# A change to a kernel

A Trainium2 kernel in raw Bass. Each change is traced through the code before it is run; then its result is given, and at the end why.

## The inputs

The reference program's inputs, by name, type and shape:

~~~text
x: float32 [3125, 256]
src: int32 [100000]
dst: int32 [100000]
edge_type_8: int32 [100000]
edge_weight: float32 [100000]
node_vec: float32 [3125]
L0_gnn_W1: float32 [256, 128]
L0_gnn_b1: float32 [128]
L0_gnn_W2: float32 [128, 64]
L0_gnn_b2: float32 [64]
L0_gnn_W3: float32 [64, 128]
L0_gnn_b3: float32 [128]
L0_gnn_W4: float32 [128, 256]
L0_gnn_b4: float32 [256]
L1_gnn_gat_w: float32 [256, 256]
L1_gnn_gat_a_src: float32 [4, 64]
L1_gnn_gat_a_tgt: float32 [4, 64]
L1_gnn_gat_b: float32 [256]
L1_gnn_ln_local_g: float32 [256]
L1_gnn_ln_local_b: float32 [256]
L1_gnn_ln_global_g: float32 [256]
L1_gnn_ln_global_b: float32 [256]
L1_gnn_ln2_g: float32 [256]
L1_gnn_ln2_b: float32 [256]
L1_gnn_in_proj_w: float32 [512, 256]
L1_gnn_conv_w: float32 [256, 4]
L1_gnn_conv_b: float32 [256]
L1_gnn_x_proj_w: float32 [48, 256]
L1_gnn_dt_proj_w: float32 [256, 16]
L1_gnn_dt_proj_b: float32 [256]
L1_gnn_A_log: float32 [256, 16]
L1_gnn_D_param: float32 [256]
L1_gnn_out_proj_w: float32 [256, 256]
L1_gnn_wl: float32 [256, 256]
L1_gnn_wg: float32 [256, 256]
L1_gnn_ff1_w: float32 [512, 256]
L1_gnn_ff1_b: float32 [512]
L1_gnn_ff2_w: float32 [256, 512]
L1_gnn_ff2_b: float32 [256]
L2_gnn_weights: float32 [3, 8, 256, 256]
L2_gnn_roots: float32 [3, 256, 256]
L2_gnn_biases: float32 [3, 256]
L3_gnn_W: float32 [256, 128]
L3_gnn_attn_l: float32 [2, 64]
L3_gnn_attn_r: float32 [2, 64]
L3_gnn_gat_bias: float32 [128]
L3_gnn_lin_W: float32 [128, 256]
L3_gnn_lin_b: float32 [256]
~~~

## The kernel

This version passes the check below. Parts that the changes do not touch are left out, as marked.

~~~python
from contextlib import ExitStack
import concourse.bass as bass
from concourse import mybir
F32, BF16, F16, I32 = mybir.dt.float32, mybir.dt.bfloat16, mybir.dt.float16, mybir.dt.int32
ALU, ACT, AX = mybir.AluOpType, mybir.ActivationFunctionType, mybir.AxisListType
P = 128
N = 3125
D = 256
T = -(-N // P)
NP = T * P
E = 100000
C = -(-E // P)
CT = -(-C // P)
G_SUM = 4
PAD = NP - 1
HALF = NP // 2
REL = 8
BANK = 512
# ... lines 19 to 21 left out
J = 800
# ... lines 23 to 25 left out
PER = P // GD
# ... lines 27 to 31 left out
PIECES = 3
# ... lines 33 to 38 left out
    def __init__(self, sem, eng=None):
        self.sem, self.eng, self.n, self.i, self.per, self.base = sem, eng, 0, None, 0, 0
    def loop(self, i, per):
        self.base, self.n, self.i, self.per = self.n, 0, i, per
    def end(self, turns):
        assert self.n == self.per, (self.n, self.per)
        self.n, self.i = self.base + turns * self.per, None
# ... lines 46 to 51 left out
class Phase:
# ... lines 53 to 59 left out
    def sb(self, name, shape, dt=F32):
        return self.ctx.enter_context(self.nc.sbuf_tensor(f"{self.name}_{name}", shape, dt))
    def ps(self, name, shape, dt=F32):
        return self.ctx.enter_context(self.nc.psum_tensor(f"{self.name}_{name}", shape, dt))
    def sem(self, name):
        return self.ctx.enter_context(self.nc.semaphore(f"{self.name}_{name}"))
    def sems(self, *names):
        return [self.sem(n) for n in names]
    def pool_sems(self, g, n):
        return [g.pool_sems.pop(0) for _ in range(n)]
    def block(self):
        return self.ctx.enter_context(self.nc.Block())
# ... lines 72 to 79 left out
        block = ph.block()
# ... lines 81 to 96 left out
        def _(dve):
            dve.wait_ge(s_iota, 4)
            nc.vector.tensor_copy(g.tile_base[:, :], base[:, :]).then_inc(s_cast, 1)
            nc.vector.tensor_copy(g.lanes[:, :, :], lanes[:, :, :]).then_inc(s_cast, 1)
            nc.vector.tensor_copy(g.numbers[:, :], num[:, :]).then_inc(s_cast, 1)
            nc.vector.tensor_copy(g.group_number[:, :], off[:, :]).then_inc(s_cast, 1)
def edge_tables(nc, g, src, dst, kind):
    full = E // P
    tail = E - full * P
    R = CT - 1
    H = NG // 2
    W = CT * P
# ... lines 109 to 126 left out
        work = ph.sb("work", [1, 3, 3 * H])
        fine = ph.sb("fine", [P, 4, W], I32)
        fine16 = ph.sb("fine16", [P, W], F16)
        tiles = ph.sb("tiles", [1, 7, T])
# ... lines 131 to 135 left out
        s_fill, s_in, s_val, s_end, s_T, s_Tc, s_st, s_row, s_v, s_io, s_sp, s_fl, s_Tr, s_same = ph.sems(
            "fill", "in", "val", "end", "T", "Tc", "st", "row", "v", "io", "sp", "fl", "Tr", "same")
        block = ph.block()
        @block.gpsimd
        def _(pool):
            nc.gpsimd.memset(raw[:, :, R, :], PAD).then_inc(s_fill, 1)
            nc.gpsimd.iota(cnumi[:, :], [[1, C]], base=0, channel_multiplier=0).then_inc(s_io, 1)
            nc.gpsimd.iota(edge0i[:, 0:2, :], [[GD * H, 2], [GD, 2]], base=0, channel_multiplier=GD).then_inc(s_io, 1)
            nc.gpsimd.iota(edge0i[:, 2, :], [[GP, 2]], base=0, channel_multiplier=GP).then_inc(s_io, 1)
# ... lines 145 to 179 left out
        def _(act):
            act.wait_ge(s_T, 4)
            nc.scalar.copy(g.rows[:, :], psum[2][:, 0:W]).then_inc(s_Tr, 1)
# ... lines 183 to 279 left out
    first, count, shared, after = (eng.snap(r) for r in table)
# ... lines 281 to 285 left out
def adjacency(nc, g):
    with Phase(nc, "adj") as ph:
# ... lines 288 to 293 left out
        strip = [ph.sb(f"strip{u}", [P, T, P], BF16) for u in range(2)]
# ... lines 295 to 297 left out
        acc = [ph.ps(f"acc{k}", [P, BANK]) for k in range(4)]
# ... lines 299 to 301 left out
        s_io, s_num, s_mine, s_hot, s_used, s_sum, s_copied, s_strip, s_tp, s_miss, s_post, s_v, s_m, s_mt = ph.sems(
# ... lines 303 to 308 left out
        block = ph.block()
        def tiles(eng, step):
# ... lines 311 to 315 left out
        def _(dve):
# ... lines 317 to 321 left out
            done = dve.alloc_register("visits")
            dve.reg_mov(done, 0)
            slot_of = lambda a, slot: a[:, bass.ds(slot, 1)]
            with dve.Fori(0, T, 1) as t:
                dve.reg_load(table, g.groups[0:1, bass.ds(t, 1), :, :].rearrange("o t k q -> o (t k q)"))
                for k in range(PER):
                    first, count = group_of(nc, dve, table, k)
# ... lines 329 to 358 left out
        def _(pool):
            nc.gpsimd.iota(numi[:, :, :], [[1, W16], [0, 2]], base=1, channel_multiplier=0).then_inc(s_io, 1)
        @block.tensor
        def _(pe):
            pe.sem_inc(s_used, RING)
            table = [pe.alloc_register(f"group{k}") for k in range(2 * PER)]
            done = pe.alloc_register("visits")
# ... lines 366 to 369 left out
            def group(n, k):
                _, count = group_of(nc, pe, table, k)
# ... lines 372 to 479 left out
        self.s_st = ph.sem("st")
# ... lines 481 to 486 left out
def first_counts(nc, g, firsts):
    whole, below = firsts.whole, firsts.below
    with Phase(nc, "cnt") as ph:
# ... lines 490 to 495 left out
        acc = [ph.ps(f"acc{k}", [P, BANK]) for k in range(4)]
        rem = [ph.ps(f"rem{k}", [P, BANK]) for k in range(2)]
        s_io, s_num, s_mine, s_hot, s_used, s_sum, s_whole, s_rem, s_below = ph.sems(
            "io", "num", "mine", "hot", "used", "sum", "whole", "rem", "below")
        full = [ph.sb(f"full{u}", [P, W16]) for u in range(2)]
        tiles = NP0 // PER
        block = ph.block()
        @block.vector
        def _(dve):
# ... lines 505 to 509 left out
            done = dve.alloc_register("fine_visits")
            dve.reg_mov(done, 0)
            slot_of = lambda a, slot: a[:, bass.ds(slot, 1)]
            with dve.Fori(0, tiles, 1) as t:
                dve.reg_load(table, g.fine_groups[0:1, bass.ds(t, 1), :, :].rearrange("o t k q -> o (t k q)"))
                for k in range(PER):
                    first, count = group_of(nc, dve, table, k)
# ... lines 517 to 533 left out
        def _(pool):
            nc.gpsimd.iota(numi[:, :, :], [[1, W16], [0, 2]], base=1, channel_multiplier=0).then_inc(s_io, 1)
        @block.tensor
        def _(pe):
# ... lines 538 to 541 left out
            done = pe.alloc_register("fine_visits")
# ... lines 543 to 550 left out
            def group(n, k):
                _, count = group_of(nc, pe, table, k)
# ... lines 553 to 577 left out
        def _(act):
# ... lines 579 to 588 left out
            def rest(n, k):
# ... lines 590 to 604 left out
class Weights:
    def __init__(self, nc, name, ph, g, loads, turns=()):
# ... lines 607 to 614 left out
        self.s_raw, self.s_t, self.s_c, self.s_in = ph.sems(f"{name}_wraw", f"{name}_wt", f"{name}_wc", f"{name}_win")
# ... lines 616 to 618 left out
        for (w, _), r in zip(self.turns, self.raw):
            sp.dma_start(r[:, :, :], w.rearrange("(a p) i -> p a i", p=min(P, w.shape[0]))).then_inc(self.s_raw, 16)
        for to, a in self.loads:
# ... lines 622 to 632 left out
    def copy(self, act):
        for b, (n, o, no, k, ni) in enumerate(self.blocks):
            act.wait_ge(self.s_t, b + 1)
            self.nc.scalar.copy(self.turns[n][1][0:ni, k // P, o:o + no], self.tp[b % 2][0:ni, 0:no]).then_inc(self.s_c, 1)
def project(nc, name, g, x, weights, width, store, scale=None, extra=None, ones_at=None):
    chunks = [(a, min(a + BANK, width)) for a in range(0, width, BANK)]
    NC = len(chunks)
    heads = ones_at or 0
    with Phase(nc, name) as ph:
# ... lines 642 to 646 left out
        s_in = ph.sems("in0", "in1")
# ... lines 648 to 650 left out
        block = ph.block()
# ... lines 652 to 657 left out
        def _(sp):
            def step(t, i, u):
# ... lines 660 to 662 left out
                sp.sem_inc(g.waited, 1)
# ... lines 664 to 690 left out
        def _(act):
            def step(t, i, u):
                act.wait_ge(s_tp, t + 3)
                nc.scalar.copy(turned[u][:, :, :].rearrange("p k n -> p (k n)"), tp[u][:, :]).then_inc(s_turn, 1)
            turns(act, step)
        @block.vector
        def _(dve):
# ... lines 698 to 701 left out
            def step(t, i, u):
                dve.wait_ge(s_st[u], i * (16 * nst))
                for n, (a, b) in enumerate(chunks):
                    dve.wait_ge(s_mm, t * NC + (n + 1))
                    if heads:
                        nc.vector.tensor_copy(res[u][:, 0:heads * 65].rearrange("p (h c) -> p h c", c=65)[:, :, 0:64],
                                              mm[n][:, 0:heads * 64].rearrange("p (h c) -> p h c", c=64))
                        nc.vector.tensor_copy(extra[:, bass.ds(t, 1), :].rearrange("p a c -> p (a c)"),
                                              mm[n][:, heads * 64:width])
                        last = nc.vector.tensor_copy(res[u][:, heads * 65:], mm[n][:, heads * 64:width])
                    elif scale is not None:
# ... lines 713 to 718 left out
        def _(pool):
            def step(t, i, u):
                pool.wait_ge(s_done, (t + 2) * NC)
                for to, out in store(t, res[u]):
                    pool.dma_start(to, out).then_inc(s_st[u], 16)
# ... lines 724 to 798 stand in the diff
        self.stats = ph.sb(f"{name}_stats", [P, T, 6])
        self.mv = ph.sb(f"{name}_mv", [P, T, 2])
        self.std, self.less, self.eps = (ph.sb(f"{name}_{n}", [P, T]) for n in ("std", "less", "eps"))
        self.s_var, self.s_std, self.s_rec, self.s_out = ph.sems(*(f"{name}_{n}" for n in ("var", "std", "rec", "out")))
    def dve(self, nc, dve, v, x, gain=None, shift=None, before=None, done=None):
        def moments(k):
            a, b = GROUPS[k]
            if before:
                before(k, a, b)
# ... lines 808 to 813 left out
        def factors(k):
# ... lines 815 to 817 left out
            nc.vector.scalar_tensor_tensor(self.less[:, a:b], self.mv[:, a:b, 0], -1.0, self.std[:, a:b], ALU.mult,
                                           ALU.mult).then_inc(self.s_rec, 1)
        def finish(k):
            a, b = GROUPS[k]
            dve.wait_ge(self.s_out, b)
            if gain is not None:
                along = lambda r: r[:, :].unsqueeze(1).to_broadcast([P, b - a, D])
                v(nc.vector.tensor_tensor(x[:, a:b, :], x[:, a:b, :], along(gain), ALU.mult))
                v(nc.vector.tensor_tensor(x[:, a:b, :], x[:, a:b, :], along(shift), ALU.add))
            if done is not None:
                dve.sem_inc(done, 1)
# ... lines 829 to 836 left out
    def act(self, nc, act, x, before=None):
        for k in range(len(GROUPS) + 1):
# ... lines 839 to 844 left out
            if k:
                act.wait_ge(self.s_rec, k)
                for t in range(*GROUPS[k - 1]):
                    nc.scalar.activation(x[:, t, :], x[:, t, :], ACT.Identity, bias=self.less[:, t:t + 1],
                                         scale=self.std[:, t:t + 1]).then_inc(self.s_out, 1)
def nodes(a):
    return a.rearrange("(t p) f -> p t f", p=P)
def row(a):
    return a.partition_broadcast(P)
def load_x(nc, g, x, x_dram, firsts):
    with Phase(nc, "loadx") as ph:
# ... lines 856 to 861 left out
        s_z, s_st, s_v, s_d = ph.sems("z", "st", "v", "d")
        s_ld, s_low, s_ind, s_sum, s_lst, s_h = ph.sems("ld", "low", "ind", "sum", "lst", "h")
        block = ph.block()
# ... lines 865 to 893 left out
        def _(act):
            trips = act.value_load(g.low_tiles[0:1, 0:1], min_val=1, max_val=T)
            with act.Fori(0, trips, 1) as i:
# ... lines 897 to 903 left out
                act.dma_start(g.strips[bass.ds(below, P), :], low[:, :, :].rearrange("p s d -> p (s d)")).then_inc(s_lst, 16)
# ... lines 905 to 907 left out
            nc.scalar.activation(g.dinv[:, :], g.dinv[:, :], ACT.Sqrt).then_inc(s_d, 1)
        @block.sync
        def _(sp):
            sp.dma_start(x_dram[0:N, :], x).then_inc(s_st, 16)
            sp.wait_ge(s_z, 1)
            sp.dma_start(x_dram[N:NP, :], none[:, :]).then_inc(s_st, 16)
            sp.wait_ge(s_st, 32)
def gcn_tensors(top):
    F = 64
    return (top.sb("w12", [P, 2, F]), top.sb("w34", [F + 1, D]), top.sb("b1w2", [P, F]), top.sb("b2r", [P, F]),
            top.sb("b4r", [P, D]))
def gcn_weights(nc, g, ready, firsts, W1, b1, W2, b2, W3, b3, W4, b4):
    F = 64
    w12, w34, b1w2, b2r, b4r = ready
    with Phase(nc, "gcnw") as ph:
# ... lines 923 to 932 left out
        s_in, s_t, s_tc, s_m, s_b = ph.sems("in", "t", "tc", "m", "b")
        block = ph.block()
        @block.sync
        def _(sp):
            for to, a in ((w1[:, :, :], W1.rearrange("(k p) n -> p k n", p=P)), (w2[:, :], W2), (w3b[0:F, :], W3),
                          (w3b[F:F + 1, :], b3.rearrange("(o n) -> o n", o=1)), (w4[:, :], W4),
                          (b1c[:, :], b1.rearrange("(n o) -> n o", o=1)), (b2r[:, :], row(b2)), (b4r[:, :], row(b4))):
                sp.dma_start(to, a).then_inc(s_in, 16)
        @block.scalar
        def _(act):
            firsts.stored(act)
# ... lines 944 to 955 left out
        def _(dve):
            dve.wait_ge(s_in, 8 * 16)
            nc.vector.tensor_copy(b1b[:, :], b1c[:, 0:1].to_broadcast([P, P]))
# ... lines 959 to 961 left out
            dve.wait_ge(s_m, 1)
            nc.vector.tensor_copy(w12[:, :, :].rearrange("p k n -> p (k n)"), mm[:, 0:P])
            nc.vector.tensor_copy(b1w2[:, :], mm[:, P:P + F])
            nc.vector.tensor_copy(w34[:, :], mm[0:F + 1, D:2 * D])
def gcn_stack(nc, g, x_dram, ranking, early, top, w12, w34, b1w2, b2r, b4r, x_out):
# ... lines 967 to 1010 stand in the diff
            turned = [ph.sb(f"turned{u}", [F + 1, 2 * P]) for u in range(2)]
            norm = Norm(ph, "n")
            tp = [ph.ps(f"tp{u}", [F + 1, BANK]) for u in range(2)]
            mm = [ph.ps(f"mm{u}", [P, BANK]) for u in range(2)]
            s_in, s_v, s_a, s_t, s_c, s_m, s_r, s_o, s_st = ph.sems("in", "v", "a", "t", "c", "m", "r", "o", "st")
# ... lines 1016 to 1019 left out
            def _(sp):
                sp.dma_start(x[:, :, :], nodes(x_dram)).then_inc(s_in, 16)
                early.load(sp)
                for k, (a, b) in enumerate(GROUPS):
                    sp.wait_ge(s_o, k + 1)
                    sp.dma_start(nodes(x_out)[:, a:b, :], x[:, a:b, :]).then_inc(s_st, 16)
# ... lines 1026 to 1028 left out
            def _(pe):
                pe.wait_ge(s_a, 1)
                for k, pr in enumerate(pairs):
                    if k > 1:
                        pe.wait_ge(s_c, k - 1)
                    for n, t in enumerate(pr):
                        last = nc.tensor.transpose(tp[k % 2][:, n * P:(n + 1) * P], a65[:, t, :], g.ident[:, :])
# ... lines 1036 to 1045 left out
            def _(act):
                def before(group):
                    low = GROUPS[group + 1][0] if 0 < group < len(GROUPS) - 1 else 0 if group == 0 else T
                    high = GROUPS[min(group + 1, len(GROUPS) - 1)][1]
                    for k, pr in enumerate(pairs):
                        if low <= pr[0] < high:
                            act.wait_ge(s_t, k + 1)
                            nc.scalar.copy(turned[k % 2][:, 0:len(pr) * P], tp[k % 2][:, 0:len(pr) * P]).then_inc(s_c, 1)
                norm.act(nc, act, x, before)
                early.copy(act)
            @block.vector
            def _(dve):
                v = Tick(s_v, dve)
                wide = g.dinv[:, :].unsqueeze(2).to_broadcast([P, T, F + 1])
                nc.vector.tensor_tensor(a65[:, :, :], a65[:, :, :], wide, ALU.mult).then_inc(s_a, 1)
                dve.wait_ge(s_in, 16)
                def before(_, a, b):
                    mine = [k for k, pr in enumerate(pairs) if a <= pr[0] < b]
                    for k in mine:
                        pr = pairs[k]
                        dve.wait_ge(s_m, k + 1)
                        nc.vector.tensor_tensor(w[:, pr[0]:pr[-1] + 1, :],
                                                mm[k % 2][:, 0:len(pr) * D].rearrange("p (t d) -> p t d", d=D),
                                                b4r[:, :].unsqueeze(1).to_broadcast([P, len(pr), D]), ALU.add).then_inc(s_r, 1)
                    dve.wait_ge(s_r, mine[-1] + 1)
                    v(nc.vector.scalar_tensor_tensor(x[:, a:b, :], w[:, a:b, :], 0.0, x[:, a:b, :], ALU.max, ALU.add))
                norm.dve(nc, dve, v, x, before=before, done=s_o)
class Ranking:
    def __init__(self, nc, g, ph, noise):
        self.nc, self.g = nc, g
        self.key = ph.sb("key", [P, NP])
        self.keyc = ph.sb("keyc", [P, T])
        self.own = ph.sb("own", [P, T])
        self.before = ph.sb("before", [P, NP], BF16)
# ... lines 1080 to 1086 stand in the diff
        whole = N // P
        with Phase(nc, "rankk") as ph:
            nrow = ph.sb("nrow", [T, P])
            krow = ph.sb("krow", [T, P])
            owni = ph.sb("owni", [P, T], I32)
            tp = ph.ps("tp", [P, BANK])
            key_dram = nc.dram_tensor("key_row", (1, NP), F32).ap()
            s_in, s_k, s_st, s_kc, s_io, s_t, s_z = ph.sems("in", "k", "st", "kc", "io", "t", "z")
            block = ph.block()
            @block.gpsimd
            def _(pool):
                nc.gpsimd.iota(owni[:, :], [[P, T]], base=-HALF, channel_multiplier=1).then_inc(s_io, 1)
            @block.sync
            def _(sp):
# ... lines 1101 to 1107 left out
                sp.dma_start(key[:, :], row(key_dram.rearrange("o n -> (o n)"))).then_inc(s_kc, 16)
                sp.wait_ge(s_kc, 16)
            @block.tensor
            def _(pe):
                nc.tensor.transpose(tp[0:T, 0:P], g.outdeg[:, :], g.ident[:, :]).then_inc(s_t, 1)
                pe.wait_ge(s_k, 1)
                nc.tensor.transpose(tp[:, P:P + T], krow[:, :], g.ident[0:T, 0:T]).then_inc(s_t, 1)
            @block.vector
            def _(dve):
                nc.vector.memset(nrow[:, :], 1e30).then_inc(s_z, 1)
                dve.wait_ge(s_in, 32)
                dve.wait_ge(s_t, 1)
                nc.vector.tensor_tensor(krow[:, :], tp[0:T, 0:P], nrow[:, :], ALU.add).then_inc(s_k, 1)
                dve.wait_ge(s_io, 1)
# ... lines 1122 to 1144 stand in the diff
    with Phase(nc, name) as ph:
        rows = [ph.sb(f"rows{k}", [13 * W, P]) for k in range(2)]
        tp = [ph.ps(f"tp{k}", [13 * W, P]) for k in range(2)]
        s_t, s_c, s_st = ph.sems("t", "c", "st")
        block = ph.block()
        @block.tensor
        def _(pe):
            for k, (a, b) in enumerate(half):
                nc.tensor.transpose(tp[k][0:(b - a) * W, :], extra[:, a:b, :].rearrange("p t c -> p (t c)"), g.ident[:, :]).then_inc(s_t, 1)
        @block.vector
        def _(dve):
            for k, (a, b) in enumerate(half):
                dve.wait_ge(s_t, k + 1)
                nc.vector.tensor_copy(rows[k][0:(b - a) * W, :], tp[k][0:(b - a) * W, :]).then_inc(s_c, 1)
        @block.sync
        def _(sp):
            for k, (a, b) in enumerate(half):
                sp.wait_ge(s_c, k + 1)
                sp.dma_start(row_dram[:, a * P:b * P].rearrange("c (t p) -> t c p", p=P), rows[k][0:(b - a) * W, :]).then_inc(s_st, 16)
            sp.wait_ge(s_st, 16 * len(half))
def attention(nc, name, g, H, pr_dram, scores, agg_dram, by_target, floor=None, side=None):
    with Phase(nc, name) as top:
# ... lines 1167 to 1171 left out
        with Phase(nc, f"{name}m") as ph:
# ... lines 1173 to 1187 left out
            def _(sp):
# ... lines 1189 to 1192 left out
                def step(t, i, u):
# ... lines 1194 to 1196 left out
                    sp.sem_inc(g.waited, 1)
# ... lines 1198 to 1203 left out
            def _(dve):
                dve.sem_inc(s_used, 2)
                def step(t, i, u):
                    dve.wait_ge(s_in[u], (i + 1) * 16)
                    dve.sem_inc(g.waited, 1)
                    for h in range(H):
                        if isinstance(t, int) and t == 0:
                            dve.wait_ge(s_row[h], 16)
                        last = nc.vector.tensor_tensor_reduce(out=junk[:, h, 0:N], in0=srow[:, h, 0:N], in1=gone[u][:, 0:N], scale=1.0,
                                                              scalar=-3e38, op0=ALU.subtract, op1=ALU.max,
                                                              accum_out=top4[:, u, h:h + 1])
# ... lines 1215 to 1240 left out
        U = 5
        HP = H // 2
        NB = NJ * HP
        with Phase(nc, f"{name}x") as ph:
# ... lines 1245 to 1256 left out
            agg = ph.sb("agg", [65, 2, J])
            acc = [[ph.ps(f"acc{k}_{h}", [65, 2, BANK]) for h in range(2)] for k in range(2)]
# ... lines 1259 to 1261 left out
            s_z, s_bent, s_e, s_w, s_used, s_sum, s_out, s_st = ph.sems("z", "bent", "e", "w", "used", "sum", "out", "st")
            s_mp, s_low = ph.sems("mp", "low")
            R = T // U
# ... lines 1265 to 1280 left out
            def _(sp):
# ... lines 1282 to 1284 left out
                if by_target:
                    for j in range(NJ):
                        at = slice(j * J, (j + 1) * J)
# ... lines 1288 to 1308 left out
            def _(dve):
                v = Tick(s_v, dve)
                if by_target:
                    for j in range(NJ):
                        at = slice(j * J, (j + 1) * J)
# ... lines 1314 to 1373 left out
            def _(act):
# ... lines 1375 to 1401 left out
                def end(i, k):
# ... lines 1403 to 1410 left out
                    at, hp = columns(act, i, k)
# ... lines 1412 to 1456 left out
def heads_to_nodes(nc, name, g, H, agg_dram, out, floor=None):
    with Phase(nc, name) as ph:
        part = [ph.sb(f"part{u}", [65, H, P]) for u in range(2)]
        den = ph.sb("den", [P, H])
        tp = [ph.ps(f"tp{u}", [P, BANK]) for u in range(2)]
        s_in = ph.sems("in0", "in1")
        s_t, s_o, s_v = ph.sems("t", "o", "v")
        block = ph.block()
# ... lines 1465 to 1510 left out
        s_z, s_in, s_m = ph.sems("z", "in", "m")
        block = ph.block()
        @block.vector
        def _(dve):
            nc.vector.memset(diag[:, :, :], 0.0).then_inc(s_z, 1)
            dve.wait_ge(s_m, 1)
            nc.vector.tensor_copy(out[:, :, H * 64:H * 66], mm[:, :].rearrange("p (k c) -> p k c", k=2))
# ... lines 1518 to 1527 left out
        def _(pe):
            pe.wait_ge(s_in, 2 * H * 16)
            for k in range(2):
                for o in range(K):
                    last = nc.tensor.matmul(mm[:, k * 2 * H:(k + 1) * 2 * H], turned[:, o, k * P:(k + 1) * P], diag[:, o, :],
                                            start=o == 0, stop=o == K - 1)
            last.then_inc(s_m, 1)
class SortedInput:
# ... lines 1536 to 1538 left out
    def beside(self, ph, block):
# ... lines 1540 to 1542 left out
        rows = buf[:, :].rearrange("p (t d) -> p t d", d=D)
# ... lines 1544 to 1612 left out
            rows = ph.sb("rows", [P, 3, D])
# ... lines 1614 to 1619 left out
            def _(pe):
                late.turn(pe)
# ... lines 1622 to 1651 left out
            def _(act):
                for k, (a, b) in enumerate(GROUPS):
                    act.wait_ge(s_a, k + 1)
                    nc.scalar.activation(w[:, a:b, :], w[:, a:b, :], ACT.Exp).then_inc(s_e, 1)
                norm.act(nc, act, h)
                late.copy(act)
def load_all(nc, name, jobs):
    with Phase(nc, name) as ph:
        s_in = ph.sem("in")
        block = ph.block()
        @block.sync
        def _(sp):
            for to, a in jobs:
                with nc.allow_non_contiguous_dma(reason="small parameters"):
                    sp.dma_start(to, a).then_inc(s_in, 16)
            sp.wait_ge(s_in, 16 * len(jobs))
# ... lines 1668 to 1670 left out
        block = ph.block()
# ... lines 1672 to 1685 left out
    def _(pe):
        for q, (n, a, b) in enumerate(todo):
            if q >= 4:
                pe.wait_ge(s_ev, q - 3)
            rows, terms = jobs[n]
            for k, (w, x) in enumerate(terms):
                last = nc.tensor.matmul(mm[q % 4][0:rows, 0:b - a], w, x[:, a:b], start=k == 0, stop=k == len(terms) - 1)
            last.then_inc(s_mm, 1)
    @block.scalar
    def _(act):
        for q, (n, a, b) in enumerate(todo):
            act.wait_ge(s_mm, q + 1)
            evict(n, a, b, mm[q % 4][0:jobs[n][0], 0:b - a]).then_inc(s_ev, 1)
class MambaWeights:
    def __init__(self, nc, g, ph, conv_w, conv_b, x_w, dt_w, dt_b, A_log, D_par, out_w):
        S, R, K = 16, 16, 4
# ... lines 1702 to 1714 left out
def mamba(nc, g, own, raw_dram, z_dram, ym_dram):
    S, R, K = 16, 16, 4
    dbc_dram = nc.dram_tensor("dbc", (R + 2 * S, NP), F32).ap()
    xc_dram = nc.dram_tensor("conv_x", (2, P, NP), F32).ap()
    with Phase(nc, "mam") as top:
# ... lines 1720 to 1741 left out
                def _(act):
                    for k in range(2):
                        act.wait_ge(s_c, k + 1)
                        nc.scalar.activation(xsT[:, k, :], xsT[:, k, :], ACT.Silu, bias=cols[:, 0, k:k + 1])
                @block.sync
                def _(sp):
                    for k in range(2):
                        if k:
                            sp.wait_ge(s_in, 16 * k)
                        sp.dma_start(raw[:, k, K - 1:], raw_dram[k]).then_inc(s_in, 16)
            with Phase(nc, "mamad") as pp:
                dbc = pp.sb("dbc", [R + 2 * S, NP])
                s_st = pp.sem("st")
                with Phase(nc, "mamae") as pq:
                    s_st = pq.sem("st")
# ... lines 1757 to 1761 left out
                    def _(sp):
                        sp.dma_start(xc_dram.rearrange("k p n -> p k n"), xsT[:, :, :]).then_inc(s_st, 16)
                        sp.wait_ge(s_st, 16)
                with Phase(nc, "mamag") as pq:
                    s_st = pq.sem("st")
# ... lines 1767 to 1771 left out
                    def _(sp):
                        sp.dma_start(dbc_dram, dbc[:, :]).then_inc(s_st, 16)
                        sp.wait_ge(s_st, 16)
# ... lines 1775 to 1778 left out
                def _(act):
                    a = Tick(s_a, act)
                    a(nc.scalar.activation(u[:, :, :], dt[:, :, :], ACT.Abs))
                    a(nc.scalar.activation(u[:, :, :], u[:, :, :], ACT.Exp, scale=-1.0))
                    act.wait_ge(s_v, 1)
                    a(nc.scalar.activation(u[:, :, :], u[:, :, :], ACT.Ln, bias=one[:, 0:1]))
                    nc.scalar.activation(A[:, :, :], A[:, :, :], ACT.Exp).then_inc(s_a, 1)
                @block.vector
                def _(dve):
                    v = Tick(s_v, dve)
                    v(nc.vector.memset(one[:, :], 1.0))
                    dve.wait_ge(s_a, 4)
                    v(nc.vector.scalar_tensor_tensor(dt[:, :, :], dt[:, :, :], 0.0, u[:, :, :], ALU.max, ALU.add))
                    v(nc.vector.tensor_tensor(u[:, :, :], dt[:, :, :], xsT[:, :, :], ALU.mult))
                    v(nc.vector.tensor_scalar(A[:, :, :], A[:, :, :], -1.0, None, ALU.mult))
        with Phase(nc, "mamb") as mid:
            yT = mid.sb("yT", [P, 2, NP])
            for ct in range(2):
                with Phase(nc, f"mamb{ct}") as ph:
                    RB, RS = 4, 3
# ... lines 1799 to 1801 left out
                    acc = ph.ps("acc", [P, 4 * BANK])
# ... lines 1803 to 1820 left out
                    def _(pool):
                        for q, (half, n) in enumerate(todo):
                            r = 2 * q
                            pool.wait_ge(s_bc[r % RB], 16 * (r // RB + 1))
                            if q >= RS:
                                pool.wait_ge(s_y, q - RS + 1)
                            nc.gpsimd.tensor_tensor(st[q % RS][:, :], u[:, ct, when(half)], bc[r % RB][:, :], ALU.mult).then_inc(s_x, 1)
# ... lines 1828 to 1879 left out
                def _(sp):
                    sp.dma_start(xc[:, :, :], xc_dram.rearrange("k p n -> p k n")).then_inc(s_in, 16)
                    sp.dma_start(z[:, :, :], z_dram.rearrange("k p n -> p k n")).then_inc(s_in, 16)
                    sp.wait_ge(s_e, len(pairs))
                    sp.dma_start(nodes(ym_dram), outv).then_inc(s_st, 16)
                    sp.wait_ge(s_st, 16)
                @block.vector
                def _(dve):
                    v = Tick(s_v, dve)
                    dve.wait_ge(s_in, 32)
                    for k in range(2):
                        v(nc.vector.scalar_tensor_tensor(yT[:, k, :], xc[:, k, :], cols[:, 2, k:k + 1], yT[:, k, :], ALU.mult, ALU.add))
                        v(nc.vector.tensor_tensor(yT[:, k, :], yT[:, k, :], z[:, k, :], ALU.mult))
                    dve.sem_inc(s_r, 1)
# ... lines 1894 to 1905 left out
                def _(act):
                    for q, pr in enumerate(pairs):
                        act.wait_ge(s_m, q + 1)
                        nc.scalar.copy(outv[:, pr[0]:pr[-1] + 1, :].rearrange("p t d -> p (t d)"), mm[q % 2][:, 0:len(pr) * D]).then_inc(s_e, 1)
# ... lines 1910 to 1924 left out
            rows = ph.sb("rows", [P, 2, D])
# ... lines 1926 to 1943 left out
            def _(pool):
                for t in range(T):
                    at = bass.IndirectOffsetOnAxis(ap=g.rank[:, t:t + 1], axis=0)
                    pool.indirect_dma_start(y[:, t, :], None, ym_dram, at).then_inc(s_m, 16)
                pool.wait_ge(s_m, 16 * T)
            @block.tensor
            def _(pe):
                early.turn(pe)
# ... lines 1952 to 1961 left out
            def _(act):
                early.copy(act)
                norm.act(nc, act, y)
# ... lines 1965 to 1977 left out
            less = ph.sb("less", [P, T])
# ... lines 1979 to 1991 left out
            def _(sp):
                beside.load(sp)
                beside.loaded(sp)
# ... lines 1995 to 2148 left out
            def _(pool):
                for j in range(T):
                    nc.gpsimd.tensor_tensor(x[:, j, :], x[:, j, :], outer[:, 1, :], ALU.add).then_inc(s_shift, 1)
                for a, b in BUNCH:
                    pool.wait_ge(s_out, b)
                    pool.dma_start(nodes(x_out)[:, a:b, :], x[:, a:b, :]).then_inc(s_st, 16)
                pool.wait_ge(s_st, 16 * len(BUNCH))
# ... lines 2156 to 2159 left out
        rows = ph.sb("rows", [P, 2, D])
        inner = Norm(ph, "a")
        outer = Norm(ph, "b")
        s_in, s_row, s_v, s_o, s_st = ph.sems("in", "row", "v", "o", "st")
        block = ph.block()
# ... lines 2165 to 2194 left out
            def _(pe):
                beside.turn(pe)
# ... lines 2197 to 2210 left out
        def _(act):
            if gain is not None:
                inner.act(nc, act, h)
            outer.act(nc, act, x)
            if beside:
                beside.copy(act)
# ... lines 2217 to 2223 left out
        own = top.sb("own", [P, T, D])
# ... lines 2225 to 2236 left out
def gather_sum(nc, name, g, table, own, final=None, then=None):
    B, R = G_SUM, SLOTS
# ... lines 2239 to 2241 left out
        rows = [ph.sb(f"rows{k}", [P, R, PIECES * D], BF16) for k in range(B)]
        at = ph.sb("at", [P, R * B], I32)
# ... lines 2244 to 2246 left out
        acc = [ph.ps(f"acc{u}", [P, BANK]) for u in range(2)]
        s_in = ph.pool_sems(g, R)
        s_landed, s_at, s_lane, s_hot, s_used, s_seen, s_sum, s_part, s_res = ph.sems(
            "landed", "at", "lane", "hot", "used", "seen", "sum", "part", "res")
# ... lines 2251 to 2287 left out
        block = ph.block()
# ... lines 2289 to 2533 left out
            def end(a):
                nc.tensor.matmul(acc[a][:, 0:1], g.zeros[:, 0:P], g.zeros[:, 0:1], start=False, stop=True).then_inc(s_sum, 1)
# ... lines 2536 to 2714 left out
    F = H * 64
    def __init__(self, nc, ph, x_dram, x_out, W, a_l, a_r):
        self.x_dram, self.x_out, self.W, self.a_l, self.a_r = x_dram, x_out, W, a_l, a_r
# ... lines 2718 to 2720 left out
    H, F, x_dram, scores, pr_dram = final.H, final.F, final.x_out, final.scores, final.pr_dram
# ... lines 2722 to 2731 left out
        part = [ph.sb(f"part{u}", [65, H, P]) for u in range(3)]
# ... lines 2733 to 2742 left out
        std, less, eps = (ph.sb(n, [P, T]) for n in ("std", "less", "eps"))
# ... lines 2744 to 2749 left out
        s_w, s_x, s_eps, s_tp, s_den, s_rcp, s_h, s_tq, s_c, s_m, s_join, s_bn, s_mv, s_std, s_inv, s_fac, s_out = ph.sems(
            "w", "x", "eps", "tp", "den", "rcp", "h", "tq", "c", "m", "join", "bn", "mv", "std", "inv", "fac", "out")
        block = ph.block()
# ... lines 2753 to 2900 left out
    first, count = (eng.snap(r) for r in (table[k], table[PER + k]))
# ... lines 2902 to 2904 left out
    return eng.snap(done, min_val=0, max_val=NG * -(-C // Q))
# ... lines 2906 to 2913 left out
        rest = [ph.sb(f"rest{n}", [P, 2, D]) for n in range(NC)]
# ... lines 2915 to 2921 left out
        s_in = ph.sems("in0", "in1")
# ... lines 2923 to 2925 left out
        block = ph.block()
# ... lines 2927 to 3034 left out
    at = t if isinstance(t, int) else act.snap(t)
# ... lines 3036 to 3059 left out
        def sb(name, shape, dt=F32):
            return ctx.enter_context(nc.sbuf_tensor(f"g_{name}", shape, dt))
# ... lines 3062 to 3065 left out
        g.zeros = sb("zeros", [P, BANK], BF16)
        g.numbers = sb("numbers", [P, NP], F16)
# ... lines 3068 to 3081 left out
        g.rows = sb("rows", [P, CT * P], I32)
# ... lines 3083 to 3085 left out
        g.ident16 = sb("ident16", [P, P], BF16)
        g.strips_before = sb("strips_before", [1, 32], I32)
        g.indeg = sb("indeg", [P, T])
        g.dinv = sb("dinv", [P, T])
        g.rank = sb("rank", [P, T], I32)
        g.adj = dram("adj", (NP, NP))
        g.strips = dram("strips", (2 * NP, NP), BF16)
# ... lines 3093 to 3097 left out
        g.waited = ctx.enter_context(nc.semaphore("waited"))
        g.pool_sems = [ctx.enter_context(nc.semaphore(f"pool_dma{n}")) for n in range(36)]
        def clear():
            free = nc.free_semaphores
            nc.all_engine_barrier(sems_to_clear=range(min(free), max(free) + 1))
        g.clear = clear
# ... lines 3104 to 3156 left out
    rest = [given(names) for names in (_GCN, _LOCAL, _SSM, _MIX, _REL, _LAST)]
# ... lines 3158 to 3161 left out
~~~

## The check

Each version is built for the chip and then run in the instruction-level simulator with its race detector on. The run must end, and the outputs must be finite and agree with the reference within bounds. A version can fail by a data race, a semaphore race, a deadlock, NaN or inf, wrong values, a read of memory that it has not written, or a refusal by the build. The simulator fills memory that was never written with NaN and refuses most reads of bytes that still belong to an earlier tile. The race detector takes semaphore waits and drains, with what follows from them, as order. Queue order serves between TensorE's matmuls and transposes, except in the row-tile case below; on another engine it does not order a compute instruction's write after an earlier compute instruction's read, whatever the distance. It also counts as data races, when nothing orders them, two engines on one PSUM bank and 32-partition quadrant, reads included; two matmuls from different row tiles of one tiling mode into one bank and quadrant; and two Pool instructions in which different Q7 cores both read or both write the same 16 partitions, the cores being counted from each operand's start partition. A wait on an engine's compute instruction covers its earlier compute instructions. Most reads of SBUF or PSUM bytes last written under another tensor's name are refused, padding included.

## Change 1, to the kernel above

~~~diff
--- before.py
+++ after.py
@@ -724,75 +724,137 @@
             turns(pool, step)
             pool.wait_ge(s_st[0], (T - T // 2) * 16 * nst)
             pool.wait_ge(s_st[1], (T // 2) * 16 * nst)
-def aggregate(nc, name, g, F, y, out, beside=None, y_dram=None):
-    U = 5
-    W = 3 * F
-    with Phase(nc, name) as ph:
+def aggregates(nc, g, ranking, y_dram, b1w2, b2r, a65):
+    U, R = 5, 4
+    F = [64, 64, 65, 65]
+    W = [3 * f for f in F]
+    with Phase(nc, "agg") as ph:
         strip = [ph.sb(f"strip{u}", [P, NP], BF16) for u in range(U)]
-        split = ph.sb("split", [P, T, W], BF16)
-        rest = ph.sb("rest", [P, T, F])
-        sums = ph.sb("sums", [P, T, W])
+        split = [ph.sb(f"split{u}", [P, T, W[-1]], BF16) for u in range(2)]
+        rest = ph.sb("rest", [P, T, F[-1]])
+        sums = ph.sb("sums", [P, T, W[-1]])
+        y = ph.sb("y", [P, T, F[-1]])
+        a64 = ph.sb("a64", [P, T, F[0]])
         acc = [ph.ps(f"acc{u}", [P, BANK]) for u in range(U)]
-        s_in = ph.sems(*(f"in{u}" for u in range(U)))
-        s_free = ph.sems(*(f"free{u}" for u in range(U)))
-        s_y, s_split, s_sum, s_out, s_v = ph.sems("y", "split", "sum", "out", "v")
-        part = lambda k: split[:, :, k * F:(k + 1) * F]
+        s_in = [ph.sems(*(f"in{n}_{u}" for u in range(U))) for n in range(R)]
+        s_free = [ph.sems(*(f"free{n}_{u}" for u in range(U))) for n in range(R)]
+        s_split, s_sum, s_out = (ph.sems(*(f"{k}{n}" for n in range(R))) for k in ("split", "sum", "out"))
+        s_y = ph.sems(*(f"y{k}" for k in range(T // U)))
+        s_v, s_bent, s_sig = ph.sems("v", "bent", "sig")
+        batch = lambda k: slice(k * U, (k + 1) * U)
         block = ph.block()
         def strips_of(eng, i):
             return (eng.value_load(g.strips_before[0:1, 1:2], min_val=1, max_val=2),
                     eng.value_load(g.strips_before[0:1, bass.ds(i, 1)], min_val=0, max_val=2 * T))
         @block.sync
         def _(sp):
-            if y_dram is not None:
-                sp.dma_start(y[:, :, :], nodes(y_dram)).then_inc(s_y, 16)
-            with sp.Fori(0, T // U, 1) as i:
-                count, before = strips_of(sp, i)
-                for u in range(U):
-                    with sp.Fori(0, count, 1) as q:
-                        a = sp.snap(q * NP + (i * (U * P) + u * P))
-                        sp.wait_ge(s_free[u], before + q + 1)
+            for k in range(T // U):
+                sp.dma_start(y[:, batch(k), 0:F[0]], nodes(y_dram)[:, batch(k), :]).then_inc(s_y[k], 16)
+            for n in range(R):
+                if n:
+                    count, _ = strips_of(sp, 0)
+                    full = sp.snap(count * (T // U) + 1)
+                    for u in range(U):
+                        sp.wait_ge(s_free[n - 1][u], full)
                         sp.sem_inc(g.waited, 1)
-                        sp.dma_start(strip[u][:, :], g.strips[bass.ds(a, P), :]).then_inc(s_in[u], 16)
+                with sp.Fori(0, T // U, 1) as i:
+                    count, before = strips_of(sp, i)
+                    for u in range(U):
+                        with sp.Fori(0, count, 1) as q:
+                            a = sp.snap(q * NP + (i * (U * P) + u * P))
+                            sp.wait_ge(s_free[n][u], before + q + 1)
+                            sp.sem_inc(g.waited, 1)
+                            sp.dma_start(strip[u][:, :], g.strips[bass.ds(a, P), :]).then_inc(s_in[n][u], 16)
         @block.tensor
         def _(pe):
-            for u in range(U):
-                pe.sem_inc(s_free[u], 1)
-            pe.sem_inc(s_out, U)
-            pe.wait_ge(s_split, 1)
-            with pe.Fori(0, T // U, 1) as i:
-                count, before = strips_of(pe, i)
+            for n in range(R):
                 for u in range(U):
-                    pe.wait_ge(s_out, i * U + (u + 1))
-                    nc.tensor.matmul(acc[u][:, 0:W], g.ident16[:, :],
-                                     split[:, bass.ds(i * U + u, 1), :].rearrange("p t w -> p (t w)"), start=True, stop=False)
-                    with pe.Fori(0, count, 1) as q:
-                        pe.wait_ge(s_in[u], (before + q) * 16 + 16)
-                        for s in range(T):
-                            last = nc.tensor.matmul(acc[u][:, 0:W], strip[u][:, s * P:(s + 1) * P], split[:, s, :],
-                                                    start=False, stop=False)
-                        last.then_inc(s_free[u], 1)
-                    nc.tensor.matmul(acc[u][:, 0:W], g.zeros[:, 0:P], g.zeros[:, 0:W], start=False, stop=True).then_inc(s_sum, 1)
+                    pe.sem_inc(s_free[n][u], 1)
+                pe.sem_inc(s_out[n], U)
+            for n in range(R):
+                parts = split[n % 2]
+                if n:
+                    pe.wait_ge(s_out[n - 1], U + T)
+                with pe.Fori(0, T // U, 1) as i:
+                    count, before = strips_of(pe, i)
+                    for u in range(U):
+                        pe.wait_ge(s_out[n], i * U + (u + 1))
+                        pe.wait_ge(s_split[n], i + 1)
+                        nc.tensor.matmul(acc[u][:, 0:W[n]], g.ident16[:, :],
+                                         parts[:, bass.ds(i * U + u, 1), 0:W[n]].rearrange("p t w -> p (t w)"), start=True, stop=False)
+                        with pe.Fori(0, count, 1) as q:
+                            pe.wait_ge(s_in[n][u], (before + q) * 16 + 16)
+                            for s in range(T):
+                                if s % U == 0:
+                                    pe.wait_ge(s_split[n], s // U + 1)
+                                last = nc.tensor.matmul(acc[u][:, 0:W[n]], strip[u][:, s * P:(s + 1) * P], parts[:, s, 0:W[n]],
+                                                        start=False, stop=False)
+                            last.then_inc(s_free[n][u], 1)
+                        nc.tensor.matmul(acc[u][:, 0:W[n]], g.zeros[:, 0:P], g.zeros[:, 0:W[n]], start=False, stop=True).then_inc(s_sum[n], 1)
         @block.scalar
         def _(act):
-            with act.Fori(0, T // U, 1) as i:
-                for u in range(U):
-                    act.wait_ge(s_sum, i * U + (u + 1))
-                    nc.scalar.copy(sums[:, bass.ds(i * U + u, 1), :].rearrange("p t w -> p (t w)"),
-                                   acc[u][:, 0:W]).then_inc(s_out, 1)
+            def bent(k):
+                act.wait_ge(s_bent, k + 1)
+                nc.scalar.activation(y[:, batch(k), 0:F[1]], a64[:, batch(k), :], ACT.Sigmoid).then_inc(s_sig, 1)
+            for n in range(R):
+                for t in range(T):
+                    act.wait_ge(s_sum[n], t + 1)
+                    nc.scalar.copy(sums[:, t, 0:W[n]], acc[t % U][:, 0:W[n]]).then_inc(s_out[n], 1)
+                    if n == 1 and t % U == U - 1 and t >= U:
+                        bent(t // U - 1)
+                if n == 1:
+                    bent(T // U - 1)
         @block.vector
         def _(dve):
             v = Tick(s_v, dve)
-            if y_dram is not None:
-                dve.wait_ge(s_y, 16)
-            v(nc.vector.tensor_copy(part(0), y[:, :, :]))
-            v(nc.vector.tensor_tensor(rest[:, :, :], y[:, :, :], part(0), ALU.subtract))
-            v(nc.vector.tensor_copy(part(1), rest[:, :, :]))
-            nc.vector.tensor_tensor(part(2), rest[:, :, :], part(1), ALU.subtract).then_inc(s_split, 1)
-            if beside:
-                beside(dve)
-            dve.wait_ge(s_out, U + T)
-            v(nc.vector.tensor_tensor(out[:, :, :], sums[:, :, 2 * F:3 * F], sums[:, :, F:2 * F], ALU.add))
-            nc.vector.tensor_tensor(out[:, :, :], out[:, :, :], sums[:, :, 0:F], ALU.add)
+            def splits(n, k):
+                at, f = batch(k), F[n]
+                part = lambda m: split[n % 2][:, at, m * f:(m + 1) * f]
+                v(nc.vector.tensor_copy(part(0), y[:, at, 0:f]))
+                v(nc.vector.tensor_tensor(rest[:, at, 0:f], y[:, at, 0:f], part(0), ALU.subtract))
+                v(nc.vector.tensor_copy(part(1), rest[:, at, 0:f]))
+                nc.vector.tensor_tensor(part(2), rest[:, at, 0:f], part(1), ALU.subtract).then_inc(s_split[n], 1)
+            def summed(n, k):
+                at, f = batch(k), F[n]
+                a = a64[:, at, :] if n < 2 else a65[:, at, :]
+                wide = lambda w: g.dinv[:, at].unsqueeze(2).to_broadcast([P, U, w])
+                along = lambda r: r[:, :].unsqueeze(1).to_broadcast([P, U, f])
+                dve.wait_ge(s_out[n], U + (k + 1) * U)
+                v(nc.vector.tensor_tensor(a, sums[:, at, 2 * f:3 * f], sums[:, at, f:2 * f], ALU.add))
+                v(nc.vector.tensor_tensor(a, a, sums[:, at, 0:f], ALU.add))
+                if n == 3:
+                    return
+                v(nc.vector.tensor_tensor(a, a, wide(f), ALU.mult))
+                if n == 0:
+                    v(nc.vector.tensor_tensor(a, a, along(b1w2), ALU.add))
+                    v(nc.vector.tensor_tensor(y[:, at, 0:f], a, wide(f), ALU.mult))
+                elif n == 1:
+                    nc.vector.tensor_tensor(a, a, along(b2r), ALU.add).then_inc(s_bent, 1)
+                    v(nc.vector.memset(y[:, at, f:f + 1], 1.0))
+                    return
+                else:
+                    v(nc.vector.memset(a[:, :, F[0]:f], 1.0))
+                    v(nc.vector.tensor_tensor(y[:, at, :], a, wide(f), ALU.mult))
+                splits(n + 1, k)
+            def scaled(k):
+                at, f = batch(k), F[2]
+                dve.wait_ge(s_sig, k + 1)
+                v(nc.vector.tensor_tensor(y[:, at, :], y[:, at, :], g.dinv[:, at].unsqueeze(2).to_broadcast([P, U, f]), ALU.mult))
+                splits(2, k)
+            for k in range(T // U):
+                dve.wait_ge(s_y[k], 16)
+                splits(0, k)
+            for n in range(R):
+                rows = list(range(n * T // R, (n + 1) * T // R))
+                ranking.rows(dve, rows[0:2])
+                for k in range(T // U):
+                    summed(n, k)
+                    if n == 1 and k:
+                        scaled(k - 1)
+                    ranking.rows(dve, rows[k + 2:k + 3])
+                if n == 1:
+                    scaled(T // U - 1)
+            ranking.done(dve)
 GROUPS = [(0, 6), (6, 12), (12, 18), (18, T)]
 class Norm:
     def __init__(self, ph, name):
@@ -967,44 +1029,10 @@
     F = 64
     y_dram = nc.dram_tensor("gcn_y", (NP, F), F32).ap()
     project(nc, "gcnp", g, x_dram, w12, F, lambda t, out: [(y_dram[bass.ds(t * P, P), :], out[:, :])], scale=g.dinv)
+    g.clear()
     with Phase(nc, "gcns") as st:
-        y = st.sb("y", [P, T, F + 1])
-        a64 = st.sb("a64", [P, T, F])
         a65 = st.sb("a65", [P, T, F + 1])
-        y64 = st.sb("y64", [P, T, F])
-        for n in range(4):
-            if n:
-                g.clear()
-            a, yy = (a64, y64) if n < 2 else (a65, y)
-            width = F if n < 2 else F + 1
-            aggregate(nc, f"agg{n}", g, width, yy, a, ranking.part(n), y_dram if n == 0 else None)
-            if n == 3:
-                break
-            with Phase(nc, f"gcnc{n}") as ph:
-                s_v, s_a = ph.sems("v", "a")
-                block = ph.block()
-                wide = lambda w: g.dinv[:, :].unsqueeze(2).to_broadcast([P, T, w])
-                along = lambda r: r[:, :].unsqueeze(1).to_broadcast([P, T, F])
-                @block.vector
-                def _(dve):
-                    v = Tick(s_v, dve)
-                    v(nc.vector.tensor_tensor(a[:, :, :], a[:, :, :], wide(width), ALU.mult))
-                    if n == 0:
-                        v(nc.vector.tensor_tensor(a[:, :, :], a[:, :, :], along(b1w2), ALU.add))
-                        nc.vector.tensor_tensor(y64[:, :, :], a[:, :, :], wide(F), ALU.mult)
-                    elif n == 1:
-                        nc.vector.tensor_tensor(a[:, :, :], a[:, :, :], along(b2r), ALU.add).then_inc(s_a, 1)
-                        v(nc.vector.memset(y[:, :, F:F + 1], 1.0))
-                        dve.wait_ge(s_a, 2)
-                        nc.vector.tensor_tensor(y[:, :, :], y[:, :, :], wide(F + 1), ALU.mult)
-                    else:
-                        v(nc.vector.memset(a[:, :, F:F + 1], 1.0))
-                        nc.vector.tensor_tensor(y[:, :, :], a[:, :, :], wide(F + 1), ALU.mult)
-                @block.scalar
-                def _(act):
-                    if n == 1:
-                        act.wait_ge(s_a, 1)
-                        nc.scalar.activation(y[:, :, 0:F], a[:, :, :], ACT.Sigmoid).then_inc(s_a, 1)
+        aggregates(nc, g, ranking, y_dram, b1w2, b2r, a65)
         with Phase(nc, "gcno") as ph:
             x = ph.sb("x", [P, T, D])
             w = ph.sb("w", [P, T, D])
@@ -1080,7 +1108,7 @@
         self.same = ph.sb("same", [P, NP], BF16)
         self.less = ph.sb("less", [P, NP], BF16)
         self.rank = ph.sb("rank", [P, T])
-        self.s_v = ph.sems("v0", "v1", "v2", "v3")
+        self.v = Tick(ph.sem("v"), nc.vector)
         self.noise = noise
     def keys(self):
         nc, g, key = self.nc, self.g, self.key
@@ -1122,23 +1150,17 @@
                 nc.vector.tensor_copy(self.own[:, :], owni[:, :])
                 dve.wait_ge(s_t, 2)
                 nc.vector.tensor_copy(self.keyc[:, :], tp[:, P:P + T])
-    def part(self, n):
+    def rows(self, dve, tiles):
         nc, key = self.nc, self.key
-        start, end = n * T // 4, (n + 1) * T // 4
-        def work(dve):
-            v = Tick(self.s_v[n], dve)
-            with dve.Fori(0, end - start, 1) as i:
-                v.loop(i, 3)
-                at = bass.ds(i + start, 1)
-                v(nc.vector.tensor_scalar(self.before[:, :], self.g.numbers[:, :], self.own[:, at], None, ALU.is_lt))
-                v(nc.vector.scalar_tensor_tensor(self.same[:, :], key[:, :], self.keyc[:, at], self.before[:, :],
-                                                 ALU.is_equal, ALU.mult))
-                v(nc.vector.scalar_tensor_tensor(self.less[:, :], key[:, :], self.keyc[:, at], self.same[:, :],
-                                                 ALU.is_lt, ALU.add, accum_out=self.rank[:, at]))
-            v.end(end - start)
-            if end == T:
-                nc.vector.tensor_copy(self.g.rank[:, :], self.rank[:, :])
-        return work
+        for t in tiles:
+            at = slice(t, t + 1)
+            self.v(nc.vector.tensor_scalar(self.before[:, :], self.g.numbers[:, :], self.own[:, at], None, ALU.is_lt))
+            self.v(nc.vector.scalar_tensor_tensor(self.same[:, :], key[:, :], self.keyc[:, at], self.before[:, :],
+                                                  ALU.is_equal, ALU.mult))
+            self.v(nc.vector.scalar_tensor_tensor(self.less[:, :], key[:, :], self.keyc[:, at], self.same[:, :],
+                                                  ALU.is_lt, ALU.add, accum_out=self.rank[:, at]))
+    def done(self, dve):
+        self.nc.vector.tensor_copy(self.g.rank[:, :], self.rank[:, :])
 def score_rows(nc, name, g, H, extra, row_dram, col0=0):
     W = extra.shape[2]
     half = [(0, 13), (13, T)]
~~~

### Trace

1. The hunks, in order.
- Hunk 1 replaces four `aggregate` phases with one `aggregates`. It adds a second `split` buffer, shares one `y`, `rest`, `sums` and `a64`, keeps five `acc` banks, and makes semaphores per round (`s_in[n][u]`, `s_free[n][u]`, `s_split[n]`, `s_sum[n]`, `s_out[n]`), one `s_y[k]` per batch, and single `s_bent` and `s_sig`. PE, SP, ACT and DVE get four unrolled rounds in batches of five tiles.
- Hunk 2 adds `g.clear()` after `project`, and removes the clears between rounds, the `gcnc{n}` phases, and `y`, `a64`, `y64` of `gcns`.
- Hunk 3 replaces four Ranking semaphores by one `Tick`.
- Hunk 4 turns the dynamic `part(n)` loop into static `rows(dve, tiles)` and `done`.

2. Sizes. T = 25, U = 5, NP = 3200, W = [192, 192, 195, 195]. `acc` holds at most 195 fp32 = 780 B, inside a bank. SBUF for `gcns` plus the aggregate: formerly 25,800 for y/a64/a65/y64 + 32,000 strips + 9,750 + 6,500 + 19,500 = 93,550 B; now 32,000 + 19,500 + 6,500 + 19,500 + 6,500 + 6,400 + 6,500 = 96,900 B. Growth is 3,350 B, while `gcno` loses 19,300 B of surroundings. The whole total cannot be formed. Semaphores: 20 + 20 + 12 + 5 + 3 = 60, plus 36 pool ones; the other live ones are not all printed.

3. Strips. PE does `pe.sem_inc(s_free[n][u], 1)` for every n first. SP in round 0, i = 0, q = 0 waits for 1 and loads; PE waits `s_in[0][u]` for 16 and increments `s_free` on the last of 25 matmuls. With count = 2, i = 2, q = 1, `before` = 4: SP waits for 6, PE for 96. The last trip i = 4, q = 1 leaves `s_free` = 11. Could round 1 overwrite a strip still read, since `s_free[1][u]` is already 1? `sp.wait_ge(s_free[n - 1][u], full)` with `full` = 2·5 + 1 = 11 (6 for count 1) closes it. Only one DMA per `s_in[n][u]` is in flight, so 16-counts do not mix.

4. PSUM. PE waits `s_out[n]` for i*5+u+1. At i = 0 its own increment of 5 meets it; at i = 1, u = 0 the value 6 needs ACT's copy of tile 0, the previous user of `acc[0]`; at i = 4, u = 4 the value 25 needs ACT's copy of tile 19. Between rounds, `pe.wait_ge(s_out[n - 1], U + T)` asks for 30, so all 25 copies are done. Each group opens with `start=True` in its own bank and ACT reads only after the closing zero matmul's `s_sum[n]`. The Trainium skill's PSUM page states a clearing first matmul for each accumulation group and a guard by bank; both hold.

5. Split buffers. PE waits `s_split[n]` for i+1 before the identity matmul, and for s//5+1 before source tiles s = 0, 5, 10, 15, 20. All 25 tiles are covered. Is `split[0]` rewritten for round 2 while round 0 reads it? `splits(2, k)` runs in DVE's round 1 after `s_out[1]` reaches 10 or more, which follows `s_sum[1]`, which follows all of PE's round 0. `splits(3, k)` on `split[1]` similarly follows `s_out[2]`. `splits(1, k)` writes `split[1]` before any reader. Columns 192 to 194 stay unwritten in rounds 0 and 1, and the reads stop at `0:W[n]`.

6. `sums` has a single copy. Does ACT's round 1 copy of tile 0 overwrite what DVE still reads? ACT waits `s_sum[1]` ≥ 1; before it PE passed `s_split[1]` ≥ 5 inside its first q loop (count is at least 1), and that is `splits(1, 4)`, after every `summed(0, k)`. Round 2 has `s_split[2]` = 5 from `scaled(4)`, after `summed(1, 4)`; round 3 has `splits(3, 4)`. All are ordered.

7. `y`, `a64`, `rest`. DVE reads y batch k after `s_y[k]` = 16, a semaphore per DMA. `summed(0, k)` rewrites y after the ticked read in `splits(0, k)`. In round 1 ACT's Sigmoid writes y columns 0:64 after `s_bent` ≥ k+1, a DVE instruction later than `splits(1, k)`. The memset of column 64 touches other bytes. `scaled(k)` reads 65 columns after `s_sig` ≥ k+1 and the ticked memset. `a64` is not written after Sigmoid reads it. The final subtract of `splits` has no tick but reads `rest`; the next write of that batch comes after later ticked instructions, whose waits cover it.

8. Can ACT and DVE wait on each other in round 1? ACT after t = 9 wants `s_bent` = 1, which needs `s_out[1]` = 10, already given by tiles 0 to 4. DVE does `summed(1, 1)` (`s_out` = 15, tiles 5 to 9 copied) and then `scaled(0)` wants `s_sig` = 1, which ACT gives without needing more. At the end ACT does `bent(3)` after t = 24 and then `bent(4)`; DVE does `summed(1, 4)`, `scaled(3)`, `scaled(4)`. No cycle. PE's round 1 never needs round 2's split.

9. Values. Round 0: sum, times dinv, plus b1w2, y = a·dinv, as before. Round 1: times dinv, plus b2r, sigmoid, column 1, times dinv. Round 2: a65 with 1 in column 64, y = a·dinv with 65 columns. Round 3 leaves the bare sum. Part offsets use f in both `splits` and `summed`, so 2f:3f matches W.

10. Ranking. Rows 0-5, 6-11, 12-17, 18-24. Each round takes two first, then `rows[k + 2:k + 3]` for k = 0..4: up to seven, with an empty slice at the end for six. All 25 columns are written before `done`, and the last tick precedes its copy. `Tick(ph.sem("v"), nc.vector)`: the Tick call body is left out; its count starts at 0, and `g.clear()` comes before any use, so a clear of it would be harmless. Each old part made a fresh `Tick`, its count starting at 0, on its own semaphore; one `Tick` now serves all rounds, and the clears between the rounds are gone.

11. The added clear stands after `project`, whose Pool waits for all stores on `s_st`; the Phase and Block exits are left out. Whether later phases find enough zeroed semaphores after 60 are used depends on unseen lines.

12. Operands. `parts[:, bass.ds(..., 1), 0:W[n]].rearrange("p t w -> p (t w)")` merges a size-one dim over a row of 195 with 192 taken; geometrically it is one run, and the builder's merging is not printed. The copies and Sigmoid on ACT read PSUM or SBUF legally. `a[:, :, F[0]:f]` slices a batch of a65, one column. Static unrolling adds registers for `count` and `full`; their limit is not printed.

13. Weighing. No failure follows from the printed lines. The riskiest new access is ACT reusing `sums` in the next round, closed by `pe.wait_ge(s_split[n], s // U + 1)` ahead of `s_sum`. What remains is builder limits on registers, semaphores and the size-one merge. The forecast is a pass.

Verdict before the run: it passes the check (chance of passing: 80 in 100).

### Result

The version passed the check. It also gave the right result on a Trainium2 chip.

## Why change 1 passed

A near version failed with a semaphore race:

~~~text
SemaphoreRace: DVE (I-7967) waits for semaphore $182 agg_y >= 16, which can be met by SP (I-5742) (incremented it to 16) and also by SP (I-5746) (incremented it to 80): on hardware the wait may pass after either.
~~~

From that version to this one:

~~~diff
--- before.py
+++ after.py
@@ -740,5 +740,6 @@
         s_free = [ph.sems(*(f"free{n}_{u}" for u in range(U))) for n in range(R)]
         s_split, s_sum, s_out = (ph.sems(*(f"{k}{n}" for n in range(R))) for k in ("split", "sum", "out"))
-        s_y, s_v, s_bent, s_sig = ph.sems("y", "v", "bent", "sig")
+        s_y = ph.sems(*(f"y{k}" for k in range(T // U)))
+        s_v, s_bent, s_sig = ph.sems("v", "bent", "sig")
         batch = lambda k: slice(k * U, (k + 1) * U)
         block = ph.block()
@@ -749,5 +750,5 @@
         def _(sp):
             for k in range(T // U):
-                sp.dma_start(y[:, batch(k), 0:F[0]], nodes(y_dram)[:, batch(k), :]).then_inc(s_y, 16)
+                sp.dma_start(y[:, batch(k), 0:F[0]], nodes(y_dram)[:, batch(k), :]).then_inc(s_y[k], 16)
             for n in range(R):
                 if n:
@@ -842,5 +843,5 @@
                 splits(2, k)
             for k in range(T // U):
-                dve.wait_ge(s_y, 16 * (k + 1))
+                dve.wait_ge(s_y[k], 16)
                 splits(0, k)
             for n in range(R):
~~~

The place where this could most easily have broken is the load of `y`. SP issues five DMAs with no wait between them, one per batch of five tiles, and DVE starts `splits(0, k)` as soon as batch k is in. The passing version gives each DMA its own semaphore: `.then_inc(s_y[k], 16)`, met by `dve.wait_ge(s_y[k], 16)`. Only one DMA can raise each count, so 16 means that batch has landed.

The near version put all five on one `s_y` and waited for `16 * (k + 1)`. Its message names that wait, `agg_y >= 16`, and two SP instructions that can meet it: I-5742, which took the count to 16, and I-5746, which took it to 80, five times 16. The rule comes from the message and from the Trainium skill's DMA page: a DMA's engines finish independently, so with two DMAs in flight on one semaphore, another's early increments can fill the count; one semaphore per in-flight slot. On a chip DVE could then read a batch of `y` before it has all landed (not run there).

The strip loads keep the same rule otherwise: `sp.wait_ge(s_free[n][u], before + q + 1)` leaves one DMA at a time on each `s_in[n][u]`.

The trace in hindsight. The forecast was right. Step 7 decided it ("a semaphore per DMA"), with step 3's "Only one DMA per `s_in[n][u]` is in flight"; step 13 instead ranked the reuse of `sums` as riskiest, a hazard step 6 closes correctly. Step 2's sums stand; step 10's "Rows 0-5, 6-11, 12-17, 18-24" gives six, six, six and seven, which is right; step 7's "The final subtract of `splits` has no tick" is right too, since it increments `s_split[n]`. Steps 2, 10, 11 and 12 left space, `Tick`, semaphores, registers and the merged slice to unseen lines; the pass settles that this version builds and runs with them.

To carry over. When one large load is cut into several DMAs issued without waits between them and the consumer waits batch by batch, check that each batch in flight has its own semaphore, because a running count on a shared one does not tell which batch has landed.
